# A change to a kernel

A Trainium2 kernel in raw Bass. Each change is traced through the code before it is run; then its result is given, and at the end why.

## The inputs

From the reference program:

~~~python
kernel_name = 'mk_cond_resid_d2_seqx_r4_e79b26'
~~~

The reference program's inputs, by name, type and shape:

~~~text
x: float32 [2, 1024, 256]
cond_1024: float32 [2, 256]
L0_cond_W_in: float32 [256, 256]
L0_cond_b_in: float32 [256]
L0_cond_Wih0: float32 [768, 256]
L0_cond_Whh0: float32 [768, 256]
L0_cond_bih0: float32 [768]
L0_cond_bhh0: float32 [768]
L0_cond_Wih1: float32 [768, 256]
L0_cond_Whh1: float32 [768, 256]
L0_cond_bih1: float32 [768]
L0_cond_bhh1: float32 [768]
L0_cond_W_out: float32 [256, 256]
L0_cond_b_out: float32 [256]
L0_cond_W_gate: float32 [256, 256]
L0_cond_b_gate: float32 [256]
L1_cond_router_W: float32 [512, 8]
L1_cond_router_bias: float32 [8]
L1_cond_w1: float32 [256, 512]
L1_cond_w3: float32 [256, 512]
L1_cond_w2: float32 [512, 256]
L1_cond_W1e: float32 [8, 256, 256]
L1_cond_W2e: float32 [8, 256, 256]
~~~

## The kernel

This version passes the check below. Parts that the changes do not touch are left out, as marked.

~~~python
from contextlib import ExitStack
import concourse.bass as bass
from concourse import mybir
from concourse.alu_op_type import AluOpType as ALU
ACT = mybir.ActivationFunctionType
AX = mybir.AxisListType
F32 = mybir.dt.float32
P = 128
B, T, D = 2, 1024, 256
KT = D // P
NQ = 4
U = D // NQ
UB = U // 32
# ... lines 14 to 57 stand in the diff
        return sum(1 for n, e in self.engine.items() if e == engine and self.half(n) == half)
    def past_half(self, engine, half):
        mine = [o for o in self.ops[engine] if o[0] // HALF == half]
        late = [k for k, o in enumerate(mine) if any(self.half(w) != half for w in o[2])]
        if late or half == 0:
            k = max(late, default=0)
            return half, k + 1, mine[k][0]
        before = [o for o in self.ops[engine] if o[0] // HALF == half - 1]
        return half - 1, len(before), before[-1][0]
    def past_slot(self, half):
        return max(max(self.past_half(k, half)[2] for k in self.ops), half * HALF) // 2
def gru_moe_kernel(nc, a, out):
    with ExitStack() as ctx:
        def sb(name, *shape):
            return ctx.enter_context(nc.sbuf_tensor(name, list(shape), F32))
        def sem(name):
            return ctx.enter_context(nc.semaphore(name))
        w_in = sb("w_in", P, KT, D)
        w_x = [sb(f"w_x{l}", P, KT, NQ, 3 * U) for l in range(2)]
        w_h = [sb(f"w_h{l}", P, KT, NQ, 3 * U) for l in range(2)]
        biases = [sb(f"biases{l}", P, NGATE * U) for l in range(2)]
        w_out = sb("w_out", P, KT, D)
        w_gate = sb("w_gate", P, KT, D)
        w_r = sb("w_r", P, 2 * KT, E)
# ... lines 82 to 87 left out
        b_out = sb("b_out", P, KT)
# ... lines 89 to 91 left out
        ones = sb("ones", P, ROWS)
        x_t = sb("x_t", P, KT, T * B)
        mixed = sb("mixed", P, KT, T * B + ROWS)
        hist = sb("hist", P, KT, ROWS + T * B)
        w_b = [hist[:, 0, l * NQ * NGATE * U:(l + 1) * NQ * NGATE * U].rearrange("p (q u) -> p q u", q=NQ) for l in range(2)]
        in_bias = sb("in_bias", P, KT, B)
        gate_th = sb("gate_th", P, KT, B)
        gate1 = sb("gate1", P, KT, B)
        b_gate_half = sb("b_gate_half", P, KT)
        r_bias = sb("r_bias", E, B)
        stage = [sb(f"stage{l}", P, KT, ROWS) for l in range(2)]
        cells = [sb(f"cells{l}", P, CH * STEP) for l in range(2)]
        factors = [sb(f"factors{l}", P, STEP) for l in range(2)]
        n_first = [sb(f"n_first{l}", P, ROWS, UB, 3) for l in range(2)]
        z_pre = [sb(f"z_pre{l}", P, ROWS, UB) for l in range(2)]
        n_second = [[sb(f"n_second{l}_{p}", P, ROWS, UB, 3) for p in range(2)] for l in range(2)]
        x2 = sb("x2", P, KT, TG)
        y = sb("y", P, KT, TG)
        NB = TG // 32
        score_th = sb("score_th", E, TG)
        scores = sb("scores", 32, 2, TG)
        by_tok = sb("by_tok", 32, 2, NB, 32)
        order = sb("order", 32, E)
        top = sb("top", 32, NB)
        rest = sb("rest", 32, NB, E)
        equal = sb("equal", 32, NB, E)
        lead = sb("lead", 32, NB)
        mask = sb("mask", 32, NB, E)
        sel = sb("sel", 32, NB, E)
        denom = sb("denom", 32, NB)
        big = sb("big", 32, NB)
        recip = sb("recip", 32, NB)
# ... lines 124 to 138 stand in the diff
        s_ld = sem("s_ld")
        s_xld = [sem(f"s_xld{i}") for i in range(B * T // TB)]
        s_bld = sem("s_bld")
        s_wld = [sem(f"s_wld{l}") for l in range(2)]
# ... lines 143 to 149 stand in the diff
        s_gate = sem("s_gate")
        s_stg = sem("s_stg")
        s_bps = sem("s_bps")
# ... lines 153 to 161 stand in the diff
            return range(nums[0], nums[0] + len(nums))
        first_loads = [(w_in, "w_in"), (b_in, "b_in"), (cond, "cond"), (w_gate, "w_gate"), (b_gate, "b_gate"), (w_r, "w_r")]
        gru_loads = [[(w_x[l], f"w_x{l}"), (w_h[l], f"w_h{l}")] for l in range(2)]
        late_loads = [(w_out, "w_out"), (w_1, "w_1"), (w_3, "w_3"), (w_2, "w_2"), (w_1e, "w_1e"), (w_2e, "w_2e"),
                      (b_out, "b_out"), (b_r, "b_r")]
        NTB = B * T // TB
        def load_x(sp, nb):
            sp.dma_start(x_t[:, :, nb * TB:(nb + 1) * TB], a["x_t"][:, :, nb * TB:(nb + 1) * TB]).then_inc(s_xld[nb], 16)
        def own_rows(j):
            return slice(B * j, B * j + B)
        def cell_part(ap, e):
            return ap.rearrange("p (r x) -> p r x", x=ROW)[:, :, 2 + e::ELT]
        def step_rows(l, j):
            return cells[l][:, j * STEP:(j + 1) * STEP]
        def step_cells(l, j, first=2):
            return cells[l][:, j * STEP + first:(j + 1) * STEP - 2 + first]
        def held(l):
            return cell_part(cells[l][:], 1).rearrange("p r k -> p k r")
        def state_tile(l, j, kt):
            return held(l)[:, kt, 0:B * (j + 1)]
# ... lines 182 to 190 stand in the diff
                mm = pe.matmul(ps[strip], w[:, strip], x, start=start, stop=stop, tile_position=(0, 32 * g),
                               skip_group_check=True)
# ... lines 193 to 221 stand in the diff
            if j:
# ... lines 223 to 280 stand in the diff
            own = own_rows(j)
            v.wait_ge(s["for_n"], 2 * (j + 1))
            v.tensor_tensor_scan(n_scan[l], n_first[l][:, own].rearrange("p i b e -> p (i b e)"),
                                 n_second[l][p][:, own].rearrange("p i b e -> p (i b e)"), 0.0, ALU.mult, ALU.add)\
                .then_inc(s["n"], 1)
        def dve_h(v, l, t):
            p, j = t // CH % 2, t % CH
            s = sets[l][p]
            if j == 0:
                v.wait_ge(s["pool"], 1)
            v.wait_ge(s["for_h"], 2 * (j + 1))
            v.tensor_tensor_scan(step_cells(l, (j + 1) % CH, 0), factors[l][:, 2:], step_cells(l, j), 0.0, ALU.mult, ALU.add)\
                .then_inc(s["h"], 1)
        def dve_slots(v, s0, n, base):
# ... lines 295 to 319 stand in the diff
            act.wait_ge(s["turn"], 2 * j + 1)
# ... lines 321 to 350 stand in the diff
                pool.wait_ge(sets[l][p]["h"], j)
            elif t:
                pool.wait_ge(sets[l][1 - p]["go"], 1)
                pool.wait_ge(sets[l][1 - p]["h"], CH)
            pool.tensor_scalar(cell_part(step_rows(l, j), 3), cell_part(step_rows(l, j), 1), 0.5, None, ALU.mult)\
                .then_inc(sets[l][p]["for_h"], 1)
# ... lines 357 to 374 stand in the diff
                    if s == T:
                        pool.wait_ge(sets[0][1 - p]["go"], 1)
# ... lines 377 to 382 stand in the diff
                    pool_half(pool, 1, t1)
# ... lines 384 to 397 stand in the diff
                    if t is not None and t % CH == 0:
                        p = t // CH % 2
                        now = sets[l][p]
                        sp.wait_ge(now["pe"], 1)
                        sp.wait_ge(now["turn"], 1)
                        sp.wait_ge(now["for_n"], 2)
                        sp.wait_ge(now["for_h"], 2)
                        sp.wait_ge(now["pool"], 2 - l)
                        sp.sem_clear(numbers(sets[l][1 - p]))
                        sp.sem_inc(now["go"], 1)
                m = s - MLAG
                if not 0 <= m < T:
                    continue
                for half in range(2):
                    if m % BODY != mix.past_slot(half):
                        continue
                    for k in mix.ops:
                        in_set, count, _ = mix.past_half(k, half)
# ... lines 416 to 423 stand in the diff
        def wait_for(eng, name):
            eng.wait_ge(m_sets[mix.half(name)][mix.engine[name]], mix.value[name])
        def mixture_at(eng, engine, s, part, base):
            m = s - MLAG
            if not 0 <= m < T:
                return
            group, h = m // BODY, m % BODY * 2 + part
            for at, name, waits, issue in mix.ops[engine]:
                if at != h:
                    continue
                for w in waits:
                    wait_for(eng, w)
                half = h // HALF
# ... lines 437 to 445 stand in the diff
                    eng.wait_ge(m_sets[half]["go"], 1)
                issue(eng, base + group * TG).then_inc(m_sets[half][engine], 1)
        def product(ps, w, x, start, stop):
# ... lines 449 to 471 stand in the diff
                        w = feature_tile((w_1, w_3)[h][:, kt], i)
                    else:
                        w = feature_tile(w_1e[:, i, kt], h)
                    mix.add("pe", f"up{u}_{h}{kt}", free if h == kt == 0 else (),
                            product(ups[u % 2][:, h], w, x2[:, kt], h == kt == 0, kt == KT - 1))
# ... lines 477 to 500 stand in the diff
            for k, w in enumerate(tiles):
# ... lines 502 to 508 stand in the diff
        in_order = order[:].unsqueeze(1).to_broadcast(per_expert)
        each = lambda t: t[:].unsqueeze(2).to_broadcast(per_expert)
        flat = lambda t: t.rearrange("p n e -> p (n e)")
        def leader(k, after, values, chosen):
            return [
                (f"top{k}", after, lambda v, col: v.tensor_reduce(top[:], values, AX.X, ALU.max)),
                (f"equal{k}", f"top{k}", lambda v, col: v.tensor_tensor(equal[:], values, each(top), ALU.is_equal)),
                (f"place{k}", f"equal{k}", lambda v, col: v.tensor_tensor(equal[:], equal[:], in_order, ALU.mult)),
                (f"lead{k}", f"place{k}", lambda v, col: v.tensor_reduce(lead[:], equal[:], AX.X, ALU.max)),
# ... lines 518 to 534 left out
            ("scale", "recip", lambda v, col: v.tensor_tensor(recip[:], recip[:], big[:], ALU.mult)),
# ... lines 536 to 540 left out
        def route(n):
# ... lines 542 to 544 left out
        for u in range(SH):
            up(u)
            if u >= 1:
                nonlinear(u - 1)
            route(3)
            if u >= 2:
                down(u - 2)
        nonlinear(SH - 1)
# ... lines 553 to 569 stand in the diff
                nonlinear(u - 1)
            down(u - 2)
# ... lines 572 to 579 stand in the diff
        block = ctx.enter_context(nc.Block())
        NSET = 9
        @block.sync
        def _(sp):
            for t, name in first_loads:
                sp.dma_start(t[:], a[name]).then_inc(s_ld, 16)
            load_x(sp, 0)
            for t, name in gru_loads[0]:
                sp.dma_start(t[:], a[name]).then_inc(s_wld[0], 16)
# ... lines 589 to 595 stand in the diff
                sp.dma_start(t[:], a[name]).then_inc(s_wld[1], 16)
            for t, name in late_loads:
                sp.dma_start(t[:], a[name]).then_inc(s_mld, 16)
            run(sp, sp_slots)
        @block.tensor
        def _(pe):
            pe.wait_ge(s_ld, 16 * len(first_loads))
            for m in range(KT):
                for kt in range(KT):
                    pe.matmul(banks[0][:, B * m:B * m + B], feature_tile(w_gate[:, kt], m), cond[:, kt, :],
                              start=(kt == 0), stop=(kt == KT - 1))
            for kt in range(KT):
# ... lines 608 to 624 stand in the diff
            for l in range(2):
                v.memset(w_b[l][:], 0.0).then_inc(s_set, 1)
            v.memset(ones[:], 1.0).then_inc(s_set, 1)
            for l in range(2):
                v.memset(n_first[l][:, :, :, 0], 0.0)
                v.memset(n_first[l][:, :, :, 1], 0.5)
                for p in range(2):
                    v.memset(n_second[l][p][:, :, :, 1], 0.5)
                v.memset(factors[l][:].rearrange("p (r x) -> p r x", x=ROW)[:, :, 0:2], 0.0)
                v.memset(cell_part(factors[l][:], 0), 0.0)
                v.memset(cell_part(factors[l][:], 1), -1.0)
                last = v.memset(cell_part(factors[l][:], 3), 0.5)
            last.then_inc(s_set, 1)
            v.wait_ge(s_ld, 16 * len(first_loads))
            v.tensor_scalar(b_gate_half[:], b_gate[:], 0.5, None, ALU.mult)
            for b in range(B):
                last = v.tensor_tensor(in_bias[:, :, b], b_in[:], cond[:, :, b], ALU.add)
            last.then_inc(s_bias, 1)
            v.memset(cells[0][:], 0.0).then_inc(s_set, 1)
            v.memset(scores[:], 0.0).then_inc(s_set, 1)
            v.memset(comb[:], 0.0).then_inc(s_set, 1)
            v.memset(comb_t[:], 0.0).then_inc(s_set, 1)
            for e in range(E):
                v.memset(order[:, e:e + 1], float(E - e))
            v.memset(mixed[:, :, T * B:], 0.0).then_inc(s_set, 1)
            v.wait_ge(s_gate, KT + 1)
# ... lines 651 to 657 stand in the diff
        @block.scalar
        def _(act):
            act.wait_ge(s_bias, 1)
            act.wait_ge(s_cps, 1)
            for m in range(KT):
                act.activation(gate_th[:, m, :], banks[0][:, B * m:B * m + B], ACT.Tanh, bias=b_gate_half[:, m:m + 1], scale=0.5)\
# ... lines 664 to 680 stand in the diff
            pool.wait_ge(s_bias, 2)
            pool.wait_ge(s_x0, 1)
            run(pool, pool_slots)
def _gate_columns(w, order):
    import numpy as np
    g = w.reshape((3, NQ, U) + w.shape[1:])
    g = np.stack([g[i] for i in order], axis=1)
    return np.moveaxis(g.reshape((NQ, 3 * U) + w.shape[1:]), (0, 1), (-2, -1))
# ... lines 689 to 692 left out
def kernel(**inputs):
# ... lines 694 to 697 left out
    R, Z, N = 0, 1, 2
    tok = lambda v: v.transpose(2, 1, 0).reshape(D, T * B)
    arrays = {
        "x_t": _rows(tok(i["x"])), "cond": _rows(i["cond_1024"].T),
        "w_in": _rows(i["L0_cond_W_in"].T), "b_in": _rows(i["L0_cond_b_in"]),
        "w_out": _state_rows(i["L0_cond_W_out"].T), "b_out": _rows(i["L0_cond_b_out"]),
        "w_gate": _rows(_state_rows(i["L0_cond_W_gate"]).swapaxes(0, 1).reshape(D, D).T),
        "b_gate": _state_rows(i["L0_cond_b_gate"]),
        "w_r": _rows(i["L1_cond_router_W"]), "b_r": i["L1_cond_router_bias"].reshape(E, 1),
        "w_1": _rows(i["L1_cond_w1"]), "w_3": _rows(i["L1_cond_w3"]), "w_2": _rows(i["L1_cond_w2"]),
        "w_1e": i["L1_cond_W1e"].reshape(E, KT, P, HE).transpose(2, 0, 1, 3),
        "w_2e": i["L1_cond_W2e"].reshape(E, KT, P, D).transpose(2, 0, 1, 3),
# ... lines 710 to 718 stand in the diff
    a = {k: nc.dram_tensor(f"in_{k}", v.shape, F32, kind="ExternalInput").ap() for k, v in arrays.items()}
    out = nc.dram_tensor("out_y", (P, KT, T * B), F32, kind="ExternalOutput").ap()
    gru_moe_kernel(nc, a, out)
    r = run_bass_kernel_spmd(nc, [{f"in_{k}": v for k, v in arrays.items()}], core_ids=[0])
    y = r.results[0]["out_y"]
    return y.reshape(P, KT, T, B).transpose(3, 2, 1, 0).reshape(B, T, D)
~~~

## The check

Each version is built for the chip and then run in the instruction-level simulator with its race detector on. The run must end, and the outputs must be finite and agree with the reference within bounds. A version can fail by a data race, a semaphore race, a deadlock, NaN or inf, wrong values, a read of memory that it has not written, or a refusal by the build. The simulator fills memory that was never written with NaN and refuses most reads of bytes that still belong to an earlier tile.

## Change 1, to the kernel above

~~~diff
--- before.py
+++ after.py
@@ -14,44 +14,52 @@
 NGATE = 4
 CH = 16
 ROWS = CH * B
-BODY = 4 * CH
-LAG = CH + 3
+BODY = 8 * CH
+LAG = CH + 4
 ELT = 4
 ROW = 2 + UB * ELT
 STEP = B * ROW
 HS, E, HE = 512, 8, 256
 TB = 512
 TG = BODY * B
-MLAG = BODY + LAG + 4
+MLAG = BODY + LAG + 5
 SH = HS // P
 UNITS = [("s", i) for i in range(SH)] + [("e", i) for i in range(E)]
 TSTEP = 2 * BODY
 HALF = TSTEP // 2
 def places_biases(t):
     return CH <= t < T - CH
-def projection_pieces():
-    return {8: (0, 0), 10: (0, 1), 1: (1, 0), 2: (1, 1)}
+R, A = 0, 1
+def projection_pieces(l):
+    return {8: (R, None), 10: (A, 0), 12: (A, 1)} if l == 0 else {1: (R, None), 2: (A, 0), 3: (A, 1)}
+def mixing_pieces():
+    free = [s for s in range(1, BODY) if s % CH > 3]
+    pieces = [(i, q, kt) for i in range(KT, KT * B * T // TB) for q in range(2) for kt in range(KT)]
+    return dict(zip(free, pieces))
 class Mixture:
     def __init__(self):
         self.ops = {k: [] for k in ("pe", "act", "dve")}
         self.when, self.value, self.engine = {}, {}, {}
-    def add(self, engine, name, waits, issue, beside=False):
+    def transfer(self, name, after, took):
+        self.when[name], self.engine[name], self.value[name] = self.when[after] + took, "spread", 32
+        assert self.half(name) == self.half(after)
+    def add(self, engine, name, waits, issue, beside=False, even=False):
         last = self.ops[engine][-1][0] if self.ops[engine] else -1
         gap = lambda w: 2 if engine == "pe" and self.engine[w] != "pe" else 0 if engine != "pe" and self.engine[w] == "pe" else 1
         h = max([self.when[w] + gap(w) for w in waits] + [last + (0 if beside else 1)])
-        while self.busy(engine, h):
+        while self.busy(engine, h) or even and h % 2:
             h += 1
         assert h < TSTEP, (name, h)
         done_before = [n for n, e in self.engine.items() if e == engine and self.when[n] // HALF == h // HALF]
         self.when[name], self.engine[name], self.value[name] = h, engine, len(done_before) + 1
         self.ops[engine].append((h, name, waits, issue))
     def busy(self, engine, h):
-        at = ((h // 2 + MLAG) % CH, h % 2)
+        j, part = (h // 2 + MLAG) % CH, h % 2
         if engine == "pe":
-            return at[1] == 0 and at[0] in projection_pieces()
+            return part == 1 or j in projection_pieces(1)
         if engine == "act":
-            return at in ((1, 0), ((1 + LAG) % CH, 1))
-        return at in ((12, 0), (2, 0), (LAG % CH, 1))
+            return ((j - LAG) if part else j) % CH in (1, 2)
+        return (j, part) in ((13, 0), (3, 1))
     def half(self, name):
         return self.when[name] // HALF
     def total(self, engine, half):
@@ -124,15 +132,15 @@
         tie = sb("tie", 32, NB)
         comb = sb("comb", 32, NB, 32)
         comb_t = sb("comb_t", P, TG)
-        pick = sb("pick", P, E, P)
         c_all = sb("c_all", P, E, TG)
         act_t = [sb(f"act_t{i}", P, KT, TG) for i in range(2)]
         mid = sb("mid", P, 2, TG)
         hid = [sb(f"hid{i}", P, KT, TG) for i in range(2)]
+        weights = nc.dram_tensor("weights", (E, TG), F32, kind="Internal").ap()
         banks = [ctx.enter_context(nc.psum_tensor(f"bank{i}", [P, 512], F32)) for i in range(8)]
-        gates = [[banks[2 * l + p] for p in range(2)] for l in range(2)]
-        acc = banks[4][:, 0:KT * TG].rearrange("p (m n) -> p m n", m=KT)
-        misc = banks[4][:, KT * TG:].rearrange("p (m n) -> p m n", n=TG)
+        r_sums = [[banks[l][:, p * U:(p + 1) * U] for p in range(2)] for l in range(2)]
+        nz_sums = [[banks[2 + l][:, p * 3 * U:(p + 1) * 3 * U] for p in range(2)] for l in range(2)]
+        acc = banks[4][:, :].rearrange("p (m n) -> p m n", m=KT)
         ups = [banks[5 + i][:, :].rearrange("p (m n) -> p m n", n=TG) for i in range(2)]
         r_pre = [banks[7][:, ROWS * UB * l:ROWS * UB * (l + 1)].rearrange("p (i b) -> p i b", b=UB) for l in range(2)]
         n_scan = [banks[7][:, 2 * ROWS * UB + 3 * B * UB * l:2 * ROWS * UB + 3 * B * UB * (l + 1)] for l in range(2)]
@@ -143,7 +151,7 @@
         s_mld = sem("s_mld")
         s_set = sem("s_set")
         s_bias = sem("s_bias")
-        s_pick = sem("s_pick")
+        s_zero = sem("s_zero")
         s_mps = sem("s_mps")
         s_cps = sem("s_cps")
         s_mix = sem("s_mix")
@@ -153,9 +161,9 @@
         s_bsb = sem("s_bsb")
         s_x0 = sem("s_x0")
         s_hist = sem("s_hist")
-        KINDS = ("pe", "turn", "for_n", "n", "for_h", "h", "pool", "bias", "x", "xn", "go")
+        KINDS = ("r", "pe", "turn", "for_n", "n", "for_h", "h", "pool", "bias", "x", "xn", "go")
         sets = [[{k: sem(f"s_{k}{l}_{p}") for k in KINDS} for p in range(2)] for l in range(2)]
-        m_sets = [{k: sem(f"m_{k}_{p}") for k in ("pe", "dve", "act", "pool", "out", "go")} for p in range(2)]
+        m_sets = [{k: sem(f"m_{k}_{p}") for k in ("pe", "dve", "act", "spread", "out", "go")} for p in range(2)]
         def numbers(semaphores):
             nums = [s.num for s in semaphores.values()]
             assert nums == list(range(nums[0], nums[0] + len(nums)))
@@ -182,9 +190,6 @@
         def schedule(s0, n):
             for s in range(s0, s0 + n):
                 yield s, (s if s < T else None), (s - LAG if 0 <= s - LAG < T else None)
-        def mixing_at(s):
-            i, kt = divmod(s - 1, KT)
-            return (KT + i, kt) if s >= 1 and KT + i < NTB * KT else None
         def by_columns(pe, ps, w, x, start, stop):
             for g in range(NQ):
                 strip = slice(32 * g, 32 * g + 32)
@@ -193,29 +198,37 @@
             return mm
         def feature_tile(w, m):
             return w[:, m * P:(m + 1) * P]
-        def mix_input(pe, i, kt):
+        def mix_input(pe, i, q, kt):
             nb, m = divmod(i, KT)
-            if kt == 0:
+            if q == kt == 0:
                 if m == 0:
                     pe.wait_ge(s_xld[nb], 16)
                 if i >= 3:
                     pe.wait_ge(s_mix, B * (i - 2))
-            mm = by_columns(pe, banks[4 + i % 3][:], feature_tile(w_in[:, kt], m), x_t[:, kt, nb * TB:(nb + 1) * TB],
-                            kt == 0, kt == KT - 1)
-            if kt == KT - 1:
+            at = TB // 2 * q
+            mm = by_columns(pe, banks[4 + i % 3][:, at:at + TB // 2], feature_tile(w_in[:, kt], m),
+                            x_t[:, kt, nb * TB + at:nb * TB + at + TB // 2], q == kt == 0, kt == KT - 1)
+            if q == 1 and kt == KT - 1:
                 mm.then_inc(s_mps, 1)
         def place_biases(pe, l):
             for p in range(2):
                 for g in range(NQ):
-                    mm = pe.matmul(gates[l][p][32 * g:32 * g + 32, 0:NGATE * U], ones[:, :], w_b[l][:, g, :], start=True, stop=False,
+                    strip = slice(32 * g, 32 * g + 32)
+                    pe.matmul(nz_sums[l][p][strip], ones[:, :], w_b[l][:, g, 0:3 * U], start=p == 0, stop=False,
+                              tile_position=(0, 32 * g), skip_group_check=True)
+                    mm = pe.matmul(r_sums[l][p][strip], ones[:, :], w_b[l][:, g, 3 * U:], start=p == 0, stop=False,
                                    tile_position=(0, 32 * g), skip_group_check=True)
             mm.then_inc(s_bps, 1)
-        def project(pe, l, p, kt, last=None):
+        def project_r(pe, l, p):
+            for kt in range(KT):
+                for g in range(NQ):
+                    pe.matmul(r_sums[l][p][32 * g:32 * g + 32], stage[l][:, kt, :], w_x[l][:, kt, g, 2 * U:],
+                              start=False, stop=False, tile_position=(0, 32 * g), skip_group_check=True)
+        def project_zn(pe, l, p, kt):
             for g in range(NQ):
-                mm = pe.matmul(gates[l][p][32 * g:32 * g + 32, U:NGATE * U], stage[l][:, kt, :], w_x[l][:, kt, g, :],
+                mm = pe.matmul(nz_sums[l][p][32 * g:32 * g + 32, U:], stage[l][:, kt, :], w_x[l][:, kt, g, 0:2 * U],
                                start=False, stop=False, tile_position=(0, 32 * g), skip_group_check=True)
-            if last is not None:
-                mm.then_inc(last, 1)
+            return mm
         def recur(pe, l, t):
             p, j = t // CH % 2, t % CH
             s = sets[l][p]
@@ -223,58 +236,77 @@
                 pe.wait_ge(s["h"], j)
             elif t >= CH:
                 pe.wait_ge(sets[l][1 - p]["h"], CH)
-            if j == 0:
-                pe.wait_ge(sets[l][1 - p]["xn"], 1)
             if j == CH - 1 and (l == 0 or t < T - 1):
                 pe.wait_ge(s["go"], 1)
             for kt in range(KT):
                 for g in range(NQ):
-                    mm = pe.matmul(gates[l][p][32 * g:32 * g + B * (j + 1), 0:3 * U], state_tile(l, j, kt), w_h[l][:, kt, g, :],
+                    mm = pe.matmul(r_sums[l][p][32 * g:32 * g + B * (j + 1)], state_tile(l, j, kt), w_h[l][:, kt, g, 2 * U:],
+                                   start=False, stop=False, tile_position=(0, 32 * g), skip_group_check=True)
+            mm.then_inc(s["r"], 1)
+            if j == 0:
+                pe.wait_ge(sets[l][1 - p]["xn"], 1)
+            if j == 3 and places_biases(t):
+                pe.wait_ge(s["bias"], 2)
+            for kt in range(KT):
+                for g in range(NQ):
+                    mm = pe.matmul(nz_sums[l][p][32 * g:32 * g + B * (j + 1), 0:2 * U], state_tile(l, j, kt),
+                                   w_h[l][:, kt, g, 0:2 * U],
                                    start=False, stop=False, tile_position=(0, 32 * g), skip_group_check=True)
             mm.then_inc(s["pe"], 1)
+        def project_at(pe, l, s, staged):
+            piece, kt = projection_pieces(l)[s % CH]
+            p = s // CH % 2
+            t = s if l == 0 else s - 1 - LAG
+            if piece == R:
+                pe.wait_ge(sets[0][p]["pool"], staged)
+                if l == 1 and s // CH == 1:
+                    pe.wait_ge(s_wld[1], 16 * len(gru_loads[1]))
+                if t >= CH:
+                    pe.wait_ge(sets[l][p]["bias"], 2)
+                if t >= 0:
+                    pe.wait_ge(sets[l][p]["turn"], 2 * (t % CH) + 1)
+                project_r(pe, l, 1 - p)
+            else:
+                if t >= 0:
+                    pe.wait_ge(sets[l][p]["turn"], 2 * (t % CH) + 2)
+                mm = project_zn(pe, l, 1 - p, kt)
+                if kt == KT - 1:
+                    mm.then_inc(sets[l][p]["x"], 1)
         def pe_slots(pe, s0, n, base):
             for s, t0, t1 in schedule(s0, n):
-                c, j = divmod(s, CH)
-                p = c % 2
+                j = s % CH
                 if t0 is not None:
                     recur(pe, 0, t0)
-                if mixing_at(s):
-                    mix_input(pe, *mixing_at(s))
-                l, kt = projection_pieces().get(j, (None, None))
-                if l == 1 and CH <= s < T + CH:
-                    if kt == 0:
-                        pe.wait_ge(sets[0][p]["pool"], 1)
-                        if c == 1:
-                            pe.wait_ge(s_wld[1], 16 * len(gru_loads[1]))
-                        if c > 2:
-                            pe.wait_ge(sets[1][p]["bias"], 1)
-                    project(pe, 1, 1 - p, kt, sets[1][p]["x"] if kt == KT - 1 else None)
-                if l == 0 and s < T - CH:
-                    if kt == 0:
-                        pe.wait_ge(sets[0][p]["pool"], 2)
-                        if c:
-                            pe.wait_ge(sets[0][p]["bias"], 1)
-                    project(pe, 0, 1 - p, kt, sets[0][p]["x"] if kt == KT - 1 else None)
+                if s in MIXING:
+                    mix_input(pe, *MIXING[s])
+                if j in projection_pieces(1) and CH <= s < T + CH:
+                    project_at(pe, 1, s, 1)
                 mixture_at(pe, "pe", s, 0, base)
                 if t1 is not None:
                     recur(pe, 1, t1)
+                if j in projection_pieces(0) and s < T - CH:
+                    project_at(pe, 0, s, 2)
                 mixture_at(pe, "pe", s, 1, base)
         def blocks(ap):
             return ap.rearrange("p (b i) -> p b i", i=32)
         def turn_xn(v, l, p):
             v.transpose(n_second[l][p][:, :, :, 2].rearrange("p i b -> p b i"),
-                        blocks(gates[l][p][:, 3 * U:4 * U])).then_inc(sets[l][1 - p]["xn"], 1)
-        def dve_turn(v, l, t):
+                        blocks(nz_sums[l][p][:, 2 * U:])).then_inc(sets[l][1 - p]["xn"], 1)
+        def dve_turn_r(v, l, t):
+            p, j = t // CH % 2, t % CH
+            s = sets[l][p]
+            v.wait_ge(s["r"], j + 1)
+            if j == CH - 1 and t < T - 1:
+                v.wait_ge(s["go"], 1)
+            v.transpose(r_pre[l].rearrange("p i b -> p b i"), blocks(r_sums[l][p])).then_inc(s["turn"], 1)
+        def dve_turn_nz(v, l, t):
             p, j = t // CH % 2, t % CH
             s = sets[l][p]
             v.wait_ge(s["pe"], j + 1)
             if j == 0:
                 v.wait_ge(sets[l][1 - p]["xn"], 1)
-            if j == CH - 1 and t < T - 1:
-                v.wait_ge(s["go"], 1)
-            v.transpose(r_pre[l].rearrange("p i b -> p b i"), blocks(gates[l][p][:, 2 * U:3 * U])).then_inc(s["turn"], 1)
-            v.transpose(n_first[l][:, :, :, 2].rearrange("p i b -> p b i"), blocks(gates[l][p][:, 0:U])).then_inc(s["for_n"], 1)
-            v.transpose(z_pre[l][:].rearrange("p i b -> p b i"), blocks(gates[l][p][:, U:2 * U])).then_inc(s["turn"], 1)
+            v.transpose(n_first[l][:, :, :, 2].rearrange("p i b -> p b i"), blocks(nz_sums[l][p][:, 0:U])).then_inc(s["for_n"], 1)
+            v.transpose(z_pre[l][:].rearrange("p i b -> p b i"), blocks(nz_sums[l][p][:, U:2 * U])).then_inc(s["turn"], 1)
         def dve_n(v, l, t):
             p, j = t // CH % 2, t % CH
             s = sets[l][p]
@@ -295,25 +327,28 @@
             for s, t0, t1 in schedule(s0, n):
                 c, j = divmod(s, CH)
                 p = c % 2
+                if t0 is not None:
+                    dve_turn_r(v, 0, t0)
                 if 0 <= s - 1 - LAG < T:
                     dve_h(v, 1, s - 1 - LAG)
                 if t0 is not None:
-                    dve_turn(v, 0, t0)
+                    dve_turn_nz(v, 0, t0)
                     dve_n(v, 0, t0)
-                    if j == 12 and t0 < T - CH:
+                    if j == 13 and t0 < T - CH:
                         v.wait_ge(sets[0][p]["x"], 1)
                         turn_xn(v, 0, 1 - p)
                 mixture_at(v, "dve", s, 0, base)
-                if CH <= s < T + CH and j == 2:
-                    v.wait_ge(sets[1][p]["x"], 1)
-                    turn_xn(v, 1, 1 - p)
                 if t0 is not None:
                     dve_h(v, 0, t0)
                 if t1 is not None:
-                    dve_turn(v, 1, t1)
+                    dve_turn_r(v, 1, t1)
+                    dve_turn_nz(v, 1, t1)
                     dve_n(v, 1, t1)
+                if CH <= s < T + CH and j == 3:
+                    v.wait_ge(sets[1][p]["x"], 1)
+                    turn_xn(v, 1, 1 - p)
                 mixture_at(v, "dve", s, 1, base)
-        def act_step(act, l, t):
+        def act_r(act, l, t):
             p, j = t // CH % 2, t % CH
             s = sets[l][p]
             own = own_rows(j)
@@ -321,30 +356,42 @@
             if j == CH - 1 and t < T - 1:
                 act.wait_ge(s["go"], 1)
             act.activation(n_second[l][p][:, own, :, 0], r_pre[l][:, own], ACT.Tanh, scale=0.5).then_inc(s["for_n"], 1)
+            if j == 1 and places_biases(t):
+                act.activation(r_sums[l][1 - p], biases[l][:, 3 * U:], ACT.Identity).then_inc(s["bias"], 1)
+        def act_zn(act, l, t):
+            p, j = t // CH % 2, t % CH
+            s = sets[l][p]
             act.wait_ge(s["turn"], 2 * j + 2)
-            act.activation(cell_part(factors[l][:], 2), z_pre[l][:, own], ACT.Tanh, scale=0.5)
+            act.activation(cell_part(factors[l][:], 2), z_pre[l][:, own_rows(j)], ACT.Tanh, scale=0.5)
             act.wait_ge(s["n"], j + 1)
             n = n_scan[l].rearrange("p (i b e) -> p i b e", i=B, e=3)[:, :, :, 2:]
             to = step_rows(l, j).rearrange("p (i x) -> p i x", x=ROW)[:, :, 2:].rearrange("p i (b e) -> p i b e", e=ELT)[:, :, :, 0::2]
             act.activation(to, n.to_broadcast([P, B, UB, 2]), ACT.Tanh).then_inc(s["for_h"], 1)
-            if j == 1 and places_biases(t):
-                act.activation(gates[l][1 - p][:, 0:NGATE * U], biases[l][:], ACT.Identity).then_inc(s["bias"], 1)
-        def mixed_tanh(act, i):
+            if j == 2 and places_biases(t):
+                act.activation(nz_sums[l][1 - p], biases[l][:, 0:3 * U], ACT.Identity).then_inc(s["bias"], 1)
+        def mixed_tanh(act, i, b):
             nb, m = divmod(i, KT)
-            act.wait_ge(s_mps, i + 1)
-            for b in range(B):
-                act.activation(mixed[:, m, nb * TB + b:(nb + 1) * TB:B], banks[4 + i % 3][:, b::B], ACT.Tanh,
-                               bias=in_bias[:, m, b:b + 1]).then_inc(s_mix, 1)
+            if b == 0:
+                act.wait_ge(s_mps, i + 1)
+            act.activation(mixed[:, m, nb * TB + b:(nb + 1) * TB:B], banks[4 + i % 3][:, b::B], ACT.Tanh,
+                           bias=in_bias[:, m, b:b + 1]).then_inc(s_mix, 1)
         def act_slots(act, s0, n, base):
             for s, t0, t1 in schedule(s0, n):
+                done = MIXING[s - 1][0] if s - 1 in MIXING and MIXING[s - 1][1:] == (1, KT - 1) else None
                 if t0 is not None:
-                    act_step(act, 0, t0)
-                if mixing_at(s - 1) and mixing_at(s - 1)[1] == KT - 1:
-                    mixed_tanh(act, mixing_at(s - 1)[0])
+                    act_r(act, 0, t0)
+                if done is not None:
+                    mixed_tanh(act, done, 0)
                 mixture_at(act, "act", s, 0, base)
+                if t0 is not None:
+                    act_zn(act, 0, t0)
                 if t1 is not None:
-                    act_step(act, 1, t1)
+                    act_r(act, 1, t1)
+                if done is not None:
+                    mixed_tanh(act, done, 1)
                 mixture_at(act, "act", s, 1, base)
+                if t1 is not None:
+                    act_zn(act, 1, t1)
         def pool_half(pool, l, t):
             p, j = t // CH % 2, t % CH
             if j:
@@ -357,18 +404,16 @@
         def copy_states(pool, to, l, done):
             pool.tensor_copy(to[:, :, 0:ROWS - B], held(l)[:, :, B:])
             pool.tensor_copy(to[:, :, ROWS - B:], held(l)[:, :, 0:B]).then_inc(done, 1)
-        def gate_history(pool, at, done):
-            for kt in range(KT):
-                for b in range(B):
-                    rows = hist[:, kt, at + b:at + TG:B]
-                    last = pool.tensor_scalar(rows, rows, gate1[:, kt, b:b + 1], None, ALU.mult)
-            last.then_inc(done, 1)
+        def gate_history(pool, at, piece, done):
+            kt, b = divmod(piece, B)
+            rows = hist[:, kt, at + b:at + TG:B]
+            gated = pool.tensor_scalar(rows, rows, gate1[:, kt, b:b + 1], None, ALU.mult)
+            if piece == KT * B - 1:
+                gated.then_inc(done, 1)
         def pool_slots(pool, s0, n, base):
             for s, t0, t1 in schedule(s0, n):
                 c, j = divmod(s, CH)
                 p = c % 2
-                if s == CH:
-                    pool.wait_ge(s_mix, B * NTB * KT)
                 if t0 is not None:
                     pool_half(pool, 0, t0)
                 if j == 0 and s <= T:
@@ -377,6 +422,8 @@
                         pool.wait_ge(sets[0][1 - p]["h"], CH)
                     copy_states(pool, stage[1][:], 0, sets[0][p]["pool"])
                     if t0 is not None:
+                        if c % (TB // ROWS) == TB // ROWS - 1 and c < T // CH - 1:
+                            pool.wait_ge(s_mix, B * KT * ((c + 1) * ROWS // TB + 1))
                         pool.tensor_copy(stage[0][:], mixed[:, :, bass.ds(base + (c + 1) * ROWS, ROWS)])\
                             .then_inc(sets[0][p]["pool"], 1)
                 if t1 is not None:
@@ -384,14 +431,17 @@
                     if t1 % CH == 0:
                         now = sets[1][t1 // CH % 2]["pool"]
                         copy_states(pool, hist[:, :, t1 * B:t1 * B + ROWS], 1, now)
-                        if t1 and t1 % BODY == 0:
-                            pool.wait_ge(now, 1)
-                            gate_history(pool, ROWS + t1 * B - TG, now)
+                    if t1 >= BODY and t1 % BODY < KT * B:
+                        group = t1 // BODY * BODY
+                        if t1 == group:
+                            pool.wait_ge(sets[1][0]["pool"], 1)
+                        gate_history(pool, ROWS + group * B - TG, t1 - group, sets[1][0]["pool"])
                 if s == T + LAG:
                     pool.wait_ge(sets[1][1]["h"], CH)
                     copy_states(pool, hist[:, :, T * B:T * B + ROWS], 1, s_hist)
                     pool.wait_ge(s_hist, 1)
-                    gate_history(pool, ROWS + T * B - TG, s_hist)
+                    for piece in range(KT * B):
+                        gate_history(pool, ROWS + T * B - TG, piece, s_hist)
         def sp_slots(sp, s0, n, base):
             for s, t0, t1 in schedule(s0, n):
                 for l, t in ((0, t0), (1, t1)):
@@ -416,8 +466,14 @@
                         sp.wait_ge(m_sets[in_set][k], count)
                     sp.sem_clear(numbers(m_sets[1 - half]))
                     sp.sem_inc(m_sets[half]["go"], 1)
-                if m % BODY == mix.when["y1"] // 2:
-                    sp.wait_ge(m_sets[1]["dve"], mix.value["y1"])
+                if m % BODY == mix.when["comb_t"] // 2:
+                    wait_for(sp, "comb_t")
+                    sp.dma_start(weights[:], comb_t[0:E, :]).then_inc(m_sets[mix.half("spread")]["spread"], 16)
+                if m % BODY == mix.when["comb_t"] // 2 + 3:
+                    sp.wait_ge(m_sets[mix.half("spread")]["spread"], 16)
+                    sp.dma_start(c_all[:], weights[:].partition_broadcast(P)).then_inc(m_sets[mix.half("spread")]["spread"], 16)
+                if m % BODY == mix.when["y11"] // 2:
+                    sp.wait_ge(m_sets[1]["dve"], mix.value["y11"])
                     sp.dma_start(out[:, :, bass.ds(base + m // BODY * TG, TG)], y[:]).then_inc(m_sets[1]["out"], 16)
                     sp.wait_ge(m_sets[1]["out"], 16)
         mix = Mixture()
@@ -437,9 +493,8 @@
                 if name == "out00" and group == 0:
                     eng.wait_ge(s_mld, 16 * len(late_loads))
                     eng.wait_ge(s_mix, B * NTB * KT)
-                    eng.wait_ge(s_pick, 3)
                 if name == "out00" and group > 0:
-                    eng.wait_ge(m_sets[1]["dve"], mix.value["y1"])
+                    eng.wait_ge(m_sets[1]["dve"], mix.value["y11"])
                 if name == "out00":
                     eng.wait_ge(sets[1][0]["pool"] if group < T // BODY - 1 else s_hist, 2)
                 if mix.value[name] == mix.total(engine, half) and (group, half) != (T // BODY - 1, 1):
@@ -449,23 +504,26 @@
             if ps.shape[0] < P:
                 return lambda pe, col: pe.matmul(ps, w, x, start=start, stop=stop, skip_group_check=True)
             return lambda pe, col: by_columns(pe, ps, w, x, start, stop)
+        TH = TG // 2
+        def tokens(q):
+            return slice(TH * q, TH * q + TH)
         for m in range(KT):
             for kt in range(KT):
                 mix.add("pe", f"out{m}{kt}", (), lambda pe, col, m=m, kt=kt: by_columns(
-                    pe, misc[:, m], feature_tile(w_out[:, kt], m), hist[:, kt, bass.ds(col + ROWS, TG)], m == kt == 0, kt == KT - 1))
+                    pe, ups[0][:, m], feature_tile(w_out[:, kt], m), hist[:, kt, bass.ds(col + ROWS, TG)], m == kt == 0, kt == KT - 1))
         for m in range(KT):
             for q in range(2):
                 mix.add("dve", f"x2{m}{q}", (f"out{KT - 1}{KT - 1}",), lambda v, col, m=m, q=q: v.scalar_tensor_tensor(
-                    x2[:, m, TG // 2 * q:TG // 2 * (q + 1)], misc[:, m, TG // 2 * q:TG // 2 * (q + 1)], b_out[:, m:m + 1],
-                    x_t[:, m, bass.ds(col + TG // 2 * q, TG // 2)], ALU.add, ALU.add))
+                    x2[:, m, tokens(q)], ups[0][:, m, tokens(q)], b_out[:, m:m + 1],
+                    x_t[:, m, bass.ds(col + TH * q, TH)], ALU.add, ALU.add), even=True)
         for kt in range(KT):
-            mix.add("pe", f"route{kt}", ("x211",), product(misc[0:E, 0], w_r[:, kt], x2[:, kt], kt == 0, kt == KT - 1), beside=kt > 0)
+            mix.add("pe", f"route{kt}", ("x211",), product(ups[1][0:E, 0], w_r[:, kt], x2[:, kt], kt == 0, kt == KT - 1), beside=kt > 0)
         for b in range(B):
             mix.add("act", f"score{b}", (f"route{KT - 1}",), lambda act, col, b=b: act.activation(
-                score_th[:, b::B], misc[0:E, 0, b::B], ACT.Tanh, bias=r_bias[:, b:b + 1], scale=0.5))
+                score_th[:, b::B], ups[1][0:E, 0, b::B], ACT.Tanh, bias=r_bias[:, b:b + 1], scale=0.5))
         def up(u):
             kind, i = UNITS[u]
-            free = () if u < 2 else (f"gates{2 * (u - SH) - 3}" if u - SH in (2, 3) else f"act{u - 2}" if UNITS[u - 2][0] == "e" else f"hid{u - 2}",)
+            free = () if u == 0 else ("score1",) if u == 1 else (f"act{u - 2}_1" if UNITS[u - 2][0] == "e" else f"hid{u - 2}_1",)
             for h in range(2):
                 for kt in range(KT):
                     if kind == "s":
@@ -477,24 +535,31 @@
         def nonlinear(u):
             kind, i = UNITS[u]
             bank, done = ups[u % 2], f"up{u}_{1}{KT - 1}"
-            read = () if u < 2 else (f"hid{u - 2}",)
+            read = () if u < 2 else (last_hid(u - 2),)
             if kind == "s":
                 mix.add("act", f"act{u}", (done,) + read, lambda act, col: act.activation(
                     act_t[u % 2][:, 0], bank[:, 0], ACT.Tanh, scale=0.5))
-                mix.add("dve", f"mid{u}", (f"act{u}",), lambda v, col: v.scalar_tensor_tensor(
-                    mid[:, u % 2], act_t[u % 2][:, 0], 1.0, bank[:, 0], ALU.add, ALU.mult))
+                for q in range(2):
+                    mix.add("dve", f"mid{u}_{q}", (f"act{u}",), lambda v, col, q=q: v.scalar_tensor_tensor(
+                        mid[:, u % 2, tokens(q)], act_t[u % 2][:, 0, tokens(q)], 1.0, bank[:, 0, tokens(q)], ALU.add, ALU.mult))
                 freed = () if u < 2 else (f"down{u - 2}",)
-                mix.add("dve", f"hid{u}", (f"mid{u}",) + freed, lambda v, col: v.scalar_tensor_tensor(
-                    hid[u % 2][:, 0], mid[:, u % 2], 0.5, bank[:, 1], ALU.mult, ALU.mult))
+                for q in range(2):
+                    mix.add("dve", f"hid{u}_{q}", (f"mid{u}_{q}",) + freed, lambda v, col, q=q: v.scalar_tensor_tensor(
+                        hid[u % 2][:, 0, tokens(q)], mid[:, u % 2, tokens(q)], 0.5, bank[:, 1, tokens(q)], ALU.mult, ALU.mult))
             else:
-                mix.add("act", f"act{u}", (done,) + read, lambda act, col: act.activation(
-                    act_t[u % 2][:], bank[:, 0:2], ACT.Gelu))
+                for m in range(KT):
+                    mix.add("act", f"act{u}_{m}", (done,) + read, lambda act, col, m=m: act.activation(
+                        act_t[u % 2][:, m], bank[:, m], ACT.Gelu))
+        def last_hid(u):
+            return f"hid{u}_1" if UNITS[u][0] == "s" else f"hid{u}_{KT - 1}1"
         def weigh(u):
             kind, i = UNITS[u]
             if kind == "e":
                 for m in range(KT):
-                    mix.add("dve", f"hid{u}" if m == KT - 1 else f"hid{u}_{m}", (f"act{u}", f"down{u - 2}") + ((f"gates{i}",) if i < 2 else ()),
-                            lambda v, col, m=m: v.tensor_tensor(hid[u % 2][:, m], act_t[u % 2][:, m], c_all[:, i], ALU.mult))
+                    for q in range(2):
+                        mix.add("dve", f"hid{u}_{m}{q}", (f"act{u}_{m}", f"down{u - 2}") + (("spread",) if i == m == q == 0 else ()),
+                                lambda v, col, m=m, q=q: v.tensor_tensor(hid[u % 2][:, m, tokens(q)], act_t[u % 2][:, m, tokens(q)],
+                                                                         c_all[:, i, tokens(q)], ALU.mult), even=u < len(UNITS) - 2)
         def down(u):
             kind, i = UNITS[u]
             tiles = [w_2[:, i]] if kind == "s" else [w_2e[:, i, kt] for kt in range(KT)]
@@ -502,7 +567,7 @@
                 for m in range(KT):
                     last = k == len(tiles) - 1 and m == KT - 1
                     name = f"down{u}" if last else f"down{u}_{k}{m}"
-                    mix.add("pe", name, (f"hid{u}",) if k == m == 0 else (),
+                    mix.add("pe", name, (last_hid(u),) if k == m == 0 else (),
                             product(acc[:, m], feature_tile(w, m), hid[u % 2][:, k], u == k == m == 0, u == len(UNITS) - 1 and last))
         per_expert = [32, NB, E]
         biased = by_tok[:, 1, :, 0:E]
@@ -553,17 +618,11 @@
         route(len(ROUTE))
         down(SH - 2)
         down(SH - 1)
+        mix.transfer("spread", "comb_t", 12)
         for q in range(2):
             up(SH + q)
         for q in range(2):
             nonlinear(SH + q)
-        for q in range(2):
-            for i in range(4):
-                mix.add("pe", f"spread{q}{i}", () if i else ("comb_t", f"act{SH + q}"),
-                        product(ups[q][:, i], pick[:, 4 * q + i], comb_t[:], i == 0, True))
-            for k in range(2):
-                mix.add("act", f"gates{2 * q + k}", (f"spread{q}3",), lambda act, col, q=q, k=k: act.activation(
-                    c_all[:, 4 * q + 2 * k:4 * q + 2 * k + 2], ups[q][:, 2 * k:2 * k + 2], ACT.Identity))
         for u in range(SH + 2, len(UNITS) + 2):
             weigh(u - 2)
             if SH + 2 <= u - 1 < len(UNITS):
@@ -572,8 +631,10 @@
             if u < len(UNITS):
                 up(u)
         for m in range(KT):
-            mix.add("dve", f"y{m}", (f"down{len(UNITS) - 1}",), lambda v, col, m=m: v.scalar_tensor_tensor(
-                y[:, m], acc[:, m], 1.0 / 3.0, x2[:, m], ALU.mult, ALU.add))
+            for q in range(2):
+                mix.add("dve", f"y{m}{q}", (f"down{len(UNITS) - 1}",), lambda v, col, m=m, q=q: v.scalar_tensor_tensor(
+                    y[:, m, tokens(q)], acc[:, m, tokens(q)], 1.0 / 3.0, x2[:, m, tokens(q)], ALU.mult, ALU.add))
+        MIXING = mixing_pieces()
         END = T + MLAG + 1
         def run(eng, slots_of):
             slots_of(eng, 0, END, 0)
@@ -589,7 +650,8 @@
             sp.wait_ge(s_set, 2)
             for l in range(2):
                 sp.dma_start(w_b[l][0:1, :, U:NGATE * U], a[f"b_x{l}"]).then_inc(s_bld, 16)
-                sp.dma_start(w_b[l][1:2, :, 0:3 * U], a[f"b_h{l}"]).then_inc(s_bld, 16)
+                sp.dma_start(w_b[l][1:2, :, 0:2 * U], a[f"b_h{l}"][:, :, 0:2 * U]).then_inc(s_bld, 16)
+                sp.dma_start(w_b[l][1:2, :, 3 * U:], a[f"b_h{l}"][:, :, 2 * U:]).then_inc(s_bld, 16)
             for nb in range(1, NTB):
                 load_x(sp, nb)
             for t, name in gru_loads[1]:
@@ -608,17 +670,20 @@
                 mm = pe.matmul(banks[1][0:E, 0:B], w_r[:, KT + kt, :], cond[:, kt, :], start=(kt == 0), stop=(kt == KT - 1))
             mm.then_inc(s_cps, 1)
             for i in range(KT):
-                for kt in range(KT):
-                    mix_input(pe, i, kt)
-            pe.wait_ge(s_bld, 16 * 4)
+                for q in range(2):
+                    for kt in range(KT):
+                        mix_input(pe, i, q, kt)
+            pe.wait_ge(s_bld, 16 * 6)
             pe.wait_ge(s_gate, KT + 1)
             for l in range(2):
                 place_biases(pe, l)
             pe.wait_ge(s_bsb, 1)
             pe.wait_ge(s_wld[0], 16 * len(gru_loads[0]))
             pe.wait_ge(s_stg, 1)
+            project_r(pe, 0, 0)
             for kt in range(KT):
-                project(pe, 0, 0, kt, s_x0 if kt == KT - 1 else None)
+                mm = project_zn(pe, 0, 0, kt)
+            mm.then_inc(s_x0, 1)
             run(pe, pe_slots)
         @block.vector
         def _(v):
@@ -651,7 +716,8 @@
             v.tensor_scalar(gate1[:], gate_th[:], 0.5, 1.5, ALU.mult, ALU.add).then_inc(s_bias, 1)
             for l in range(2):
                 v.wait_ge(s_bps, l + 1)
-                v.tensor_copy(biases[l][:], gates[l][0][:, 0:NGATE * U]).then_inc(s_bsb, 1)
+                v.tensor_copy(biases[l][:, 0:3 * U], nz_sums[l][0])
+                v.tensor_copy(biases[l][:, 3 * U:], r_sums[l][0]).then_inc(s_bsb, 1)
             v.wait_ge(s_x0, 1)
             turn_xn(v, 0, 0)
             run(v, dve_slots)
@@ -664,17 +730,14 @@
                    .then_inc(s_gate, 1)
             act.activation(r_bias[:], banks[1][0:E, 0:B], ACT.Identity, scale=0.5).then_inc(s_gate, 1)
             for i in range(KT):
-                mixed_tanh(act, i)
+                for b in range(B):
+                    mixed_tanh(act, i, b)
             act.wait_ge(s_gate, KT + 1)
             run(act, act_slots)
         @block.gpsimd
         def _(pool):
-            pool.memset(cells[1][:], 0.0).then_inc(s_pick, 1)
-            pool.memset(pick[:], 0.0).then_inc(s_pick, 1)
-            pool.wait_ge(s_pick, 2)
-            pool.affine_select(out=pick[:], in_=pick[:], compare_op=ALU.not_equal, fill=1.0, base=0,
-                               pattern=[[-1, E], [0, P]], channel_multiplier=1).then_inc(s_pick, 1)
-            pool.wait_ge(s_pick, 3)
+            pool.memset(cells[1][:], 0.0).then_inc(s_zero, 1)
+            pool.wait_ge(s_zero, 1)
             pool.wait_ge(s_set, NSET)
             pool.wait_ge(s_mix, B * KT)
             pool.tensor_copy(stage[0][:], mixed[:, :, 0:ROWS]).then_inc(s_stg, 1)
@@ -710,9 +773,9 @@
     }
     for l in range(2):
         rows = _state_rows if l else _rows
-        arrays[f"w_x{l}"] = rows(_gate_columns(i[f"L0_cond_Wih{l}"], (Z, R, N)))
+        arrays[f"w_x{l}"] = rows(_gate_columns(i[f"L0_cond_Wih{l}"], (Z, N, R)))
         arrays[f"w_h{l}"] = _state_rows(_gate_columns(i[f"L0_cond_Whh{l}"], (N, Z, R)))
-        arrays[f"b_x{l}"] = _gate_columns(i[f"L0_cond_bih{l}"], (Z, R, N))[None]
+        arrays[f"b_x{l}"] = _gate_columns(i[f"L0_cond_bih{l}"], (Z, N, R))[None]
         arrays[f"b_h{l}"] = _gate_columns(i[f"L0_cond_bhh{l}"], (N, Z, R))[None]
     arrays = {k: np.ascontiguousarray(v) for k, v in arrays.items()}
     nc = bacc.Bacc("TRN2", target_bir_lowering=False, num_devices=1)
~~~

### Trace

1. The diff, hunk by hunk.
 - Constants: BODY 64 to 128, LAG 19 to 20, MLAG = 128+20+5 = 153, TG = 256, TSTEP 256, HALF 128. The projection table is split by layer, a mixing table is added, and `transfer`, `even` and `busy` change.
 - Buffers: `pick` goes and a DRAM tensor `weights` (8, 256) arrives. `r_sums` lies in banks 0/1, `nz_sums` in 2/3, `acc` fills bank 4, and `misc` goes.
 - Semaphores: `s_zero` replaces `s_pick`, "r" is added to KINDS, "spread" replaces "pool" in m_sets.
 - PE: mix_input in halves, place_biases split, project_r/project_zn, recur in two parts.
 - DVE and ACT: the turn and the step are split; biases are re-placed at j==1 (r) and j==2 (nz).
 - Pool: history gating in four pieces, s_mix waits. SP: weights to DRAM, broadcast back into `c_all`, out after y11.
 - Mixture: out and route move into `ups`, DVE ops are halved, the spread matmuls go. The host reorders the gates to Z, N, R.

2. PSUM geometry. U = 64, UB = 2, CH*B = 32 rows. r_sums takes 2*64 = 128 columns; nz_sums 2*192 = 384 columns, both within 512. acc: 2*256 = 512 columns, one bank. ups: 512 columns viewed as m=2 with n=256. Bank 7: r_pre 2*64 = 128, then n_scan 2*(3*2*2 = 12). All fit.

3. Do both parities sharing one bank lose has_written bits? In place_biases `start=p == 0` comes first for each strip, clearing bits of that bank and quadrant; p=1 has start=False, finds clear bits and overwrites, setting them. The PSUM page of the Trainium skill says a matmul without first_mm overwrites where clear and adds where set. `skip_group_check=True` stands. Later accumulation lands on set bits, and ACT's bias writes leave bits set, so adds continue. Closed.

4. Bank collisions now: both parities are in the same bank, so ACT's write of r_sums[l][1-p] at j==1 may meet PE's r matmuls in r_sums[l][p]. ACT at (l, t), j=1: waits turn ≥ 3, so r transpose of step t is done. PE's next r write is recur(t+1), which waits s["h"] ≥ j of t, and h needs for_h = 2(j+1), which includes ACT's final Tanh. In act_r the bias activation precedes act_zn's Tanh on the strict ACT FIFO, so recur(t+1) waits for it. Projections to r_sums by project_at for layer 0 happen at j = 8; for layer 1 at s%16 = 1, where t = s-1-20, t%16 = (s-21)%16 = 12. Bias at t%16 = 1 means s = t+20, s%16 = 5. Apart.

5. nz bank: ACT writes nz_sums[l][1-p] at j==2 after for_h's increment. The next users: PE's nz recur at j=3, `pe.wait_ge(s["bias"], 2)`, with bias 1 from r and 2 from nz. That closes PE. DVE reads nz at step 3 after s["pe"]≥4, after PE, so after the bias. Layer 1's turn_xn is at s%16 = 3, t1%16 = 15; apart. PE's r recur at j=3 uses another bank.

6. Project_r for layer 0 at s%16=8, placed after recur(pe,1): t = s; waits pool ≥ 2, bias ≥ 2 when t ≥ 16, and turn ≥ 2*8+1 = 17. Turn counts r then z per step: 17 means r transpose of step 8 done. PE writes r bank while DVE reads r of step 8? Done. Next DVE r read of step 9 waits s["r"] ≥ 10, whose matmuls follow project_r in PE order. Project_zn at j=10 and 12: turn ≥ 2j+2, z transpose of the step done; for_n's transpose precedes it on DVE. turn_xn for layer 0 at j=13 waits x ≥ 1. PE's nz matmul at step 14 comes after `h` of step 13, while turn_xn is issued after dve_n but before dve_h(0,13). So DVE order puts it ahead of h. Closed for layer 0.

7. Layer 1: project at s%16 = 1,2,3, before recur(1, t1). With t = s-21 and p = s//16%2. For s = 33: t = 12, chunk 0, p by `s // CH % 2` = 0, and t's set: t//16 = 0, parity 0. For s = 49: t = 28, chunk 1, p = 1. Fine: `sets[1][p]["turn"]` ≥ 25 for j=12. s%16=2: t%16 = 13, turn ≥ 28; s%16=3: t%16=14, turn ≥ 30. All below the clear at the next chunk. Writing r_sums[1][0] for s=17 (c=1): t = -4, waits absent; biases were placed in the preamble. s=16..: s=17 writes 1-p = 0, chunk 0. s=33 writes p=1, preamble biases as well, but `if t >= CH` guards only t ≥ 16, and places_biases at t=1 is false. Good; s=49 writes parity 0 with bias at chunk 1 (t=17). Good.
 - turn_xn at s%16=3 sits after dve_n(1,t1), t1%16 = 15, and before dve_h(1,t1), which is in slot s+1. PE's next nz write is recur(1, t1+1), waiting set h ≥ 16, after turn_xn. r part likewise. PE's recur(1,t1) at slot 3 precedes turn_xn? It is issued after project_zn; DVE's turn_nz waits pe, and turn_xn follows that. Closed.
 - xn is incremented on sets[l][1-(1-p)] = sets[1][p]; recur's j==0 waits sets[l][1-p]["xn"]. For t=16, p=1, waits set 0; turn_xn for 1-p=1 increments set 0. Consistent. For t=0, waits set 1's xn; at s=19, c=1, p=1, turn_xn(1, 0) increments set 1. Consistent.

8. Set clearing. SP clears sets[l][1-p] at t%16 == 0 after pe, turn, for_n, for_h ≥ thresholds and pool ≥ 2-l. The new "r" is implied by pe since PE runs r first. Are any waits on the old set outstanding? x and xn of old set at j=0: PE's xn wait precedes pe increment; DVE's xn wait precedes turn's nz part. SP waits turn ≥ 1, which is now only the r transpose, but for_n ≥ 2 covers ACT's for_n and DVE's n transpose, the latter after its xn wait. for_n's two incrementers: ACT r and DVE; both needed for 2. dve_h of old chunk's last step for layer 1, slot s, waits old for_h ≥ 32; it precedes dve_turn_r(1, t1) in DVE order? dve_h(1, s-1-LAG) in slot s comes ahead. Closed. ACT's old waits precede on its FIFO: old n ≥ 16 in act_zn. Closed.
 - Pool waits `sets[0][p]["pool"]`? PE's layer 1 project_r waits sets[0][p]["pool"] ≥ 1 at s=17; that set is cleared at s = 32. Layer 0's go for chunk 2 needs pe of t=32, PE later. Good. Increment: does the pool "bias" count, increments by ACT at j=1,2, waited at j=8 and s%16=1 with t%16=12, precede the clear at next chunk? Yes.

9. Pool gating: sets[1][0]["pool"]: copy_states increments to 1 at t1%128==0, then pieces t1%128 = 0..3, last one increments to 2. Tokens group = t1//128*128, chunk index multiple of 8, parity 0. The chunk's set is cleared at chunk +1 (t1 = 16). out00's wait of ≥ 2: group g at s = MLAG + 128g, m=0: t1 = 153-20 = 133 → t1%128 = 5, past the piece at 3. PE waits in slot 5 while SP clears only after chunk 17's first step, which PE issues later. The clear needs pe≥1 of the next chunk, after out00 in PE order. But is there go for pool: first incrementing on set after go of current chunk is by the existing `elif t` wait of go of the previous. The copy increments set "now" cleared when previous chunk's step 0 ran; closed by "go" wait. For layer 1 SP waits pool ≥ 1.

10. The `weights` transfer. SP waits comb_t, DMA comb_t[0:8] to DRAM, +16; three slots on waits 16, broadcast to c_all, +16, and consumers wait 32. when["spread"] = comb_t + 12 half-slots, same half asserted. Is SP blocked from starting in the next half by clears? past_half counts only pe/act/dve. c_all's rewrite for group g+1: readers are weigh ops in group g, all before y11; SP waits comb_t of g+1, whose chain comes from out00, which waits y11. DRAM read after write: waits 16. c_all written across 128 partitions, shape [128,8,256] against partition_broadcast of (8,256): matches. comb_t overwrite by next group: wait 32 is transitive.
 - Does the spread semaphore's clear hit? The set holding it is cleared when the other half is past; by then weigh ops have waited 32, DVE past. SP itself waited 16. Closed.

11. Mixing table: free slots s%16 > 3, 12 per chunk, pieces i=2..7, 24 pieces... KT*B*T/TB = 2*4 = 8, so 6*4 = 24: slots 4..15, 20..31. mixed_tanh at s-1 done, at the fourth piece. Banks 4+i%3 (4,5,6) with start only at q=kt=0: clears whole bank, q=1 overwrites on clear bits. Wait s_mix ≥ 2(i-2). Pool wait: TB/ROWS = 16, c%16==15, c<63?: T//CH = 64, but tokens T*B = 2048 rows, NTB 4, chunk 15 reads rows 512..; wait 4*(512/512+1) = 8, blocks 0,1 done. Good. The middle c=31: 4*3 = 12; c=47: 16. All s_mix stays ordered on ACT.

12. MIXING name: `MIXING = mixing_pieces()` is defined before `run`. It is a closure used at run. `R, A` at module level against kernel's local `R, Z, N`: kernel's is local, project_at's R is module. Fine.

13. Is the schedule's fit a build risk? `assert h < TSTEP` and transfer's half assertion depend on counts. PE ops: out 4, route 2, up 12*4 = 48, down 4*2+8*4 = 40: about 94. PE may use only part 0 outside j in {1,2,3}: 128*13/16 = 104 slots. Chain start plus routing latency leaves margin near ten, but the routing chain overlaps with shared units and PE stalls. Routing: `ROUTE` length partly left out, so the exact total cannot be formed. Constants chosen by the author look tuned (`even=u < len(UNITS) - 2`).

14. Bias loads: w_b order per quarter: h_N, Z, R..., now layout N|Z|xN|R. x: U: = Z,N,R; h: 0:2U = N,Z and 3U: = R. Matches nz_sums 0:3U and r_sums 3U:. s_bld counts 2+4 = 6 DMAs for two layers at three each; wait 16*6. w_h 2U: = R and 0:2U = N,Z; w_x 2U: = R, 0:2U = Z,N into U:. Consistent. ones and w_b rows as before.

15. PE's gating matmul uses bank 0 and 1 in the preamble, waits s_gate ≥ 3 before place_biases. The nz banks are untouched earlier. biases copy: DVE copies both, the increment on the second covers the in-order first. Place_biases(1) writes other banks than layer 0's copy.

16. ups[0] as out target: previous user unit 10, parity 0: act10, before y11, and out00 waits y11. up0 overwrites ups[0] with free=(): PE could write while DVE reads x2? up0 reads x2, and comes in PE order after route, which waits x211, last x2. Closed. up1 waits score1; ups[1] route reads. route into ups[1] after act11 by y11. mixed_tanh's banks: group 0 waits s_mix 16.

17. Weighing: the riskiest access is the ACT bias write beside PE and DVE in the shared bank, closed by bias 2 at j==3 and the h chain. One check: ACT's nz write at j=2 against DVE's reading of nz of step 2 (t): ACT passed n ≥ 3, after those transposes, z included by turn 6. PE zn projection for layer 1 at t%16=13,14 is apart. No fault is established; the unsummed part is the Mixture's fit. The forecast is a pass.

Verdict before the run: it passes the check (chance of passing: 77 in 100).

### Result

The version failed with a data race.

~~~text
PsumBankConflict: PSUM bank conflict (core 0): Activation READ(bank7) and the earlier DVE WRITE(bank7) both use PSUM bank 7, partitions 0-31, and nothing orders them: the earlier instruction is DVE instruction #153 and engine Activation is only synchronized with DVE instructions through #152.
Prior Instruction I-42614 : DVE StreamTranspose wait:S[s_r0_1]>=6 out=[dt.float32@bank7_set:[[512, 128], [1, 2], [2, 32]]] in=[dt.float32@bank0_set+64:[[512, 128], [1, 64]]]  update:S[s_turn0_1]++1
Current Instruction I-63271 : ACT Activation wait:S[s_n1_0]>=1 out=[dt.float32@cells1_set+2:[[320, 128], [10, 2], [2, 4]]] in=[dt.float32@bank7_set+142:[[512, 128], [3, 4], [0, 2]], 0, 1, 0] func=ActivationFunctionType.Tanh  update:S[s_for_h1_0]++1
~~~

## Trying a fix

The message sets ACT's wait on `s_n1_0` >= 1, the last Tanh of `act_zn` for layer 1, t1 = 0 in slot 20, which reads `n_scan[1]` in bank 7, against DVE #153. That transpose waits on `s_r0_1` >= 6: it is `dve_turn_r(v, 0, 21)` of slot 21, which writes `r_pre[0]`, also in bank 7. ACT knows DVE through #152 only, and #153 waits for nothing of ACT's read. The layer 0 turn used to follow `dve_h(v, 1, s - 1 - LAG)`, whose wait on `for_h` counts that Tanh; the change put `dve_turn_r(v, 0, t0)` ahead of it. A repair that keeps both buffers in bank 7 has to order the read and the turn. Banks 4 to 6 are full and banks 0 to 3 have writers of their own, so moving `r_pre` adds conflicts; issuing `dve_h` first supplies the wait already there. The other bank 7 writes follow such waits.

~~~diff
--- before.py
+++ after.py
@@ -328,9 +328,8 @@
                 c, j = divmod(s, CH)
                 p = c % 2
-                if t0 is not None:
-                    dve_turn_r(v, 0, t0)
                 if 0 <= s - 1 - LAG < T:
                     dve_h(v, 1, s - 1 - LAG)
                 if t0 is not None:
+                    dve_turn_r(v, 0, t0)
                     dve_turn_nz(v, 0, t0)
                     dve_n(v, 0, t0)
~~~

Each DVE write of bank 7 now follows ACT's previous read: `dve_h` orders the turns through `for_h`, and `dve_n` waits on `for_n`. The moved `dve_h` needs only ACT and Pool work of the slot before, so no cycle of waits arises; counts and space are unchanged. The run stopped near slot 21, so a later fault in the bias writes, the shared banks, the set clears or the mixture may still be hidden. Recounting those found none, which favours a pass. Chance of passing: 84 in 100.

The patched version passed the check.

The pass confirms that the order that the moved lines restore clears the fault, and that the first run hid no second one that this check reports; it was not run on a chip. The patch cures the fault. It gives up only the layer 0 turn's head start over layer 1's `dve_h`. The text before the patch says "moving `r_pre` adds conflicts", but that covers banks 0 to 6 only: SBUF, where `z_pre` takes a like transpose, was another place.

## Why change 1 failed

The rule goes by bank and 32-partition quadrant: two engines may not be there at once, disjoint columns included. The Trainium skill's PSUM page measures a collision error and wrong data for it. Before the change, the wait on `for_h` inside `dve_h` kept these lines apart. A chip would be harmed when the accesses overlap.

The trace in hindsight. No step visited bank 7 as a shared bank. Step 2 only sized it: "Bank 7: r_pre 2*64 = 128, then n_scan 2*(3*2*2 = 12). All fit." Steps 4 and 5 tested collisions on `r_sums` and `nz_sums` alone.

Step 8 came closest: "dve_h(1, s-1-LAG) in slot s comes ahead". That holds for `dve_turn_r(1, t1)`, but the hunk of the DVE slots shows `dve_turn_r(v, 0, t0)` above `dve_h`. Listing what DVE writes before that wait, beside `n = n_scan[l]` read in `act_zn`, would have shown the pair.

Step 17 therefore named the wrong riskiest access. Step 9 also miscounts: after the group at t1 = 128, which is chunk 8, the set is cleared once chunk 9 begins, not "chunk 17"; its conclusion is unaffected.

To carry over. When an instruction is moved ahead of a semaphore wait on its engine, list every PSUM bank it touches and check whether that wait was what kept another engine's access to the same bank, at any columns of the same quadrant, away from it.
